# A change to a kernel

A Trainium2 kernel in raw Bass. Each change is traced through the code before it is run; then its result is given, and at the end why.

## The inputs

The reference program's inputs, by name, type and shape:

~~~text
L0_attn_x: float32 [1, 2048, 128]
L0_attn_Wq: float32 [128, 1024]
L0_attn_bq: float32 [1024]
L0_attn_Wk: float32 [128, 1024]
L0_attn_bk: float32 [1024]
L0_attn_Wv: float32 [128, 1024]
L0_attn_bv: float32 [1024]
L0_attn_Wo: float32 [1024, 128]
L0_attn_bo: float32 [128]
L0_ffn_gate_w: float32 [128, 8]
L0_ffn_w1: float32 [8, 128, 512]
L0_ffn_b1: float32 [8, 512]
L0_ffn_w2: float32 [8, 512, 128]
L0_ffn_b2: float32 [8, 128]
~~~

## The kernel

This version passes the check below. Parts that the changes do not touch are left out, as marked.

~~~python
import math
from contextlib import ExitStack
import numpy as np
import concourse.bass as bass
from concourse import mybir
ALU = mybir.AluOpType
ACT = mybir.ActivationFunctionType
F32 = mybir.dt.float32
F32R = mybir.dt.float32r
U32 = mybir.dt.uint32
P = 128
T, D = 2048, 128
H, DH = 16, 64
HD = H * DH
E, F = 8, 512
EPS = 1e-5
DEN_MIN = 1e-6
NC = T // P
SC = 4
NS = NC // SC
ST = SC * P
NP = H // 2
VW = DH + 1
CS = 2 * VW
GH = 4
NG = H // GH
FB = F // P
EJ = 2
QK_JOBS = 2 * NP
KN_JOBS = 2 * SC
# ... lines 31 to 36 stand in the diff
    with ExitStack() as ctx:
        def sb(name, shape, dt=F32):
            return ctx.enter_context(nc.sbuf_tensor(name, shape, dt))
        def sem(name):
            return ctx.enter_context(nc.semaphore(name))
        ps = ctx.enter_context(nc.psum_tensor("ps", [P, 8, 512], F32))
        x_sb = sb("x_sb", [P, NC, D])
        w_hi = [sb(f"w_hi{k}", [P, HD], F32R) for k in range(3)]
        w_lo = [sb(f"w_lo{k}", [P, HD], F32R) for k in range(3)]
        wo_sb = sb("wo_sb", [P, NP, D])
        gate_sb = sb("gate_sb", [P, E])
        gate_hi = sb("gate_hi", [P, E], F32R)
        gate_lo = sb("gate_lo", [P, E], F32R)
        brows = sb("brows", [2 * NP + E * FB, P])
        bcols = sb("bcols", [P, 2 * NP + E * FB])
        bv_all = sb("bv_all", [P, HD])
        bo_all = sb("bo_all", [P, D])
        b2_sb = sb("b2_sb", [E, D])
        rot = sb("rot", [P, 2, NC])
        mask = sb("mask", [P, 2 * P])
        ident = sb("ident", [P, P])
        iota = sb("iota", [P, E])
        neg_half = sb("neg_half", [P, NC])
        mv = sb("mv", [P, NC, 2])
        st6 = sb("st6", [P, NC, 6])
        rstd = sb("rstd", [P, NC])
        veps = sb("veps", [P, NC])
        xh = sb("xh", [P, SC, D])
        xT_hi = sb("xT_hi", [P, ST], F32R)
        xT_lo = sb("xT_lo", [P, ST], F32R)
        qT = sb("qT", [P, NP, ST])
        kT = sb("kT", [P, NP, ST])
        kn = sb("kn", [P, SC, HD])
        w_in = [kn[:, k, :] for k in range(3)]
        vb = sb("vb", [P, 2, HD // 2])
        vcs = sb("vcs", [P, SC, H, 2, VW])
        cs4 = sb("cs4", [P, 2, SC])
        am = sb("am", [P, 2, 2, 2 * P])
        state = sb("state", [P, NP, CS])
        tc = sb("tc", [P, 2, 2, GH // 2, VW])
        tcs = sb("tcs", [P, 2, H, VW])
        rden = sb("rden", [P, 2, H])
        dmax = sb("dmax", [P, 2, H])
        on = sb("on", [P, 2, H, DH])
        oT = sb("oT", [P, 2, NP, P])
        x2 = sb("x2", [P, SC, D])
# ... lines 83 to 86 left out
        yh = sb("yh", [P, SC, D])
        yT_hi = sb("yT_hi", [P, ST], F32R)
        yT_lo = sb("yT_lo", [P, ST], F32R)
        yTall = sb("yTall", [P, 2, T], F32R)
        lg = sb("lg", [P, SC, E])
        top = sb("top", [P, SC, E])
        idx = sb("idx", [P, SC, E], U32)
        idxf = sb("idxf", [P, SC, 2])
        holder = sb("holder", [P, 1])
        gap = sb("gap", [P, SC])
        th = sb("th", [P, SC])
        wts = sb("wts", [P, 2, SC])
        hot = sb("hot", [P, SC, E])
        comb = sb("comb", [P, SC, E])
        comb_all = sb("comb_all", [P, NC, E])
        combT = sb("combT", [E, SC, P])
        w1_in = sb("w1_in", [P, EJ, F])
        w1_hi = w_hi[0][:].rearrange("p (j f) -> p j f", j=EJ)
        w1_lo = w_lo[0][:].rearrange("p (j f) -> p j f", j=EJ)
        b1_now = sb("b1_now", [P, EJ * FB])
        w2_sb = sb("w2_sb", [P, EJ, FB, D])
        hT = qT[:].rearrange("p (a b) t -> p a b t", a=2)
        acc = x_sb
        x_in = [sem(f"x_in{k}") for k in range(NS)]
        c_in = sem("c_in")
        wl_in = [sem(f"wl_in{k}") for k in range(3)]
        brow_in = sem("brow_in")
        memsets = sem("memsets")
        bT_ps = sem("bT_ps")
        bT_ok = sem("bT_ok")
        whi_ok = sem("whi_ok")
# ... lines 118 to 124 stand in the diff
        xTlo_ok = sem("xTlo_ok")
        big_ps = sem("big_ps")
        big_ok = sem("big_ok")
        v_ps = sem("v_ps")
        v_add = sem("v_add")
        v_cos = sem("v_cos")
        v_sin = sem("v_sin")
        cs_ok = sem("cs_ok")
        vone = sem("vone")
        sc_ps = sem("sc_ps")
        am_ok = sem("am_ok")
        o_ps = sem("o_ps")
        tc_ok = sem("tc_ok")
        tcs_ok = sem("tcs_ok")
        st_ok = sem("st_ok")
        rden_ok = sem("rden_ok")
        on_ok = sem("on_ok")
        oT_ps = sem("oT_ps")
        oT_ok = sem("oT_ok")
        wo_ps = sem("wo_ps")
        x2_ok = sem("x2_ok")
        var2 = sem("var2")
        rstd2_ok = sem("rstd2_ok")
        yh_ok = sem("yh_ok")
        yT_ps = sem("yT_ps")
        yThi_ok = sem("yThi_ok")
        yTlo_ok = sem("yTlo_ok")
        yT_all = sem("yT_all")
        lg_ps = sem("lg_ps")
        gap_ok = sem("gap_ok")
        th_ok = sem("th_ok")
        comb_ok = sem("comb_ok")
        cT_ps = sem("cT_ps")
        cT_ok = sem("cT_ok")
        b2_ps = sem("b2_ps")
        acc0_ok = sem("acc0_ok")
        w1_load = [sem(f"w1_load{j}") for j in range(EJ)]
        w2_load = [sem(f"w2_load{j}") for j in range(EJ)]
        w1hi_ok = sem("w1hi_ok")
        w1lo_ok = sem("w1lo_ok")
        b1_ok = sem("b1_ok")
        h_ps = sem("h_ps")
        h_ok = sem("h_ok")
        y_ps = sem("y_ps")
        y_ok = sem("y_ok")
        stored = sem("stored")
        block = ctx.enter_context(nc.Block())
        f32 = lambda ap: ap.bitcast(F32)
        @block.sync
# ... lines 174 to 181 stand in the diff
            sp.dma_start(wo_sb[:], Wo.rearrange("(b p) n -> p b n", p=P)).then_inc(c_in, 16)
            for j in range(EJ):
                sp.dma_start(w1_in[:, j, :], w1[j]).then_inc(w1_load[j], 16)
                sp.dma_start(w2_sb[:, j, :, :], w2[j].rearrange("(b p) d -> p b d", p=P)).then_inc(w2_load[j], 16)
            with sp.Fori(1, E // EJ) as i:
                for j in range(EJ):
                    sp.wait_ge(w1hi_ok, i * EJ + (j + 1 - EJ))
                    sp.wait_ge(w1lo_ok, i * EJ + (j + 1 - EJ))
                    sp.dma_start(w1_in[:, j, :], w1[bass.ds(i * EJ + j, 1), :, :].rearrange("e d f -> d (e f)")
                                 ).then_inc(w1_load[j], 16)
                    sp.wait_ge(y_ps, i * STEPS + (j + 1 - EJ) * NS)
                    sp.dma_start(w2_sb[:, j, :, :], w2[bass.ds(i * EJ + j, 1), :, :].rearrange("e (b p) d -> p (e b) d", p=P)
                                 ).then_inc(w2_load[j], 16)
            ov = out.rearrange("a (c p) d -> p (a c) d", p=P)
            for k in range(NS):
                sp.wait_ge(y_ok, E * NS - NS + k + 1)
                sp.dma_start(ov[:, k * SC:(k + 1) * SC, :], acc[:, k * SC:(k + 1) * SC, :]).then_inc(stored, 16)
            sp.wait_ge(stored, 16 * NS)
        @block.gpsimd
        def _(pool):
            pool.memset(neg_half[:], -0.5).then_inc(memsets, 1)
            pool.memset(state[:], 0.0).then_inc(memsets, 1)
            pool.wait_ge(memsets, 2)
            for k in range(NS):
# ... lines 206 to 225 stand in the diff
            act.dma_start(brows[NP:2 * NP, :], bk.rearrange("(r p) -> r p", p=P)).then_inc(brow_in, 16)
            act.dma_start(brows[2 * NP:, :], b1.rearrange("e (b p) -> (e b) p", p=P)).then_inc(brow_in, 16)
            act.dma_start(ident[:], c_ident).then_inc(brow_in, 16)
            act.dma_start(rot[:], c_rot.rearrange("p (a c) -> p a c", a=2)).then_inc(c_in, 16)
            act.dma_start(mask[:], c_mask).then_inc(c_in, 16)
            act.dma_start(bv_all[:], bv.rearrange("(a n) -> a n", a=1).broadcast_to([P, HD])).then_inc(c_in, 16)
            act.dma_start(bo_all[:], bo.rearrange("(a n) -> a n", a=1).broadcast_to([P, D])).then_inc(c_in, 16)
# ... lines 233 to 254 stand in the diff
                                   ACT.Copy).then_inc(big_ok, 1)
                    act.wait_ge(v_add, i * V_JOBS + m + 1)
                    if m == 0:
                        act.wait_ge(cs_ok, i + 1)
# ... lines 259 to 270 stand in the diff
                    if n >= 2:
                        act.wait_ge(tcs_ok, i * GROUPS + n - 1)
                    act.activation(tc[:, n % 2, :, :, :],
# ... lines 274 to 288 stand in the diff
                for j in range(EJ):
                    act.wait_ge(w1_load[j], i * 16 + 16)
                    act.activation(w1_hi[:, j, :], w1_in[:, j, :], ACT.Copy).then_inc(w1hi_ok, 1)
                for n in range(STEPS):
                    j = n // NS
                    if n >= 2:
                        act.wait_ge(y_ps, i * STEPS + n - 1)
                    for b in range(FB):
                        act.wait_ge(h_ps, (i * STEPS + n) * FB + b + 1)
                        bank = (n * FB + b) % 4
                        act.activation(hT[:, n % 2, b, :], ps[:, bank, :], ACT.Gelu,
                                       bias=b1_now[:, j * FB + b:j * FB + b + 1]).then_inc(h_ok, 1)
# ... lines 301 to 443 stand in the diff
                    dve.wait_ge(w1hi_ok, i * EJ + j + 1)
                    dve.tensor_tensor(w1_lo[:, j, :], w1_in[:, j, :], f32(w1_hi[:, j, :]), ALU.subtract
                                      ).then_inc(w1lo_ok, 1)
                for n in range(STEPS):
                    j, s = n // NS, n % NS
                    dve.wait_ge(y_ps, i * STEPS + n + 1)
                    for c in range(SC):
                        k = s * SC + c
                        last = dve.scalar_tensor_tensor(
                            out=acc[:, k, :], in0=ps[:, 6 + n % 2, c * D:(c + 1) * D],
                            scalar=comb_all[:, k, bass.ds(i * EJ + j, 1)], in1=acc[:, k, :],
                            op0=ALU.mult, op1=ALU.add)
                    last.then_inc(y_ok, 1)
# ... lines 457 to 488 stand in the diff
                        pe.wait_ge(v_add, i * V_JOBS + m - 1)
                    split3(ps[:, 4 + m % 2, :], (xT_hi, xT_lo), (w_hi[2], w_lo[2]),
                           lambda t: t[:, c * P:(c + 1) * P], lambda t: t[:, half * 512:half * 512 + 512]
                           ).then_inc(v_ps, 1)
                    j = QK_JOBS + m
                    pe.wait_ge(big_ok, i * BIG_JOBS + j - 3)
                    for q in range(4):
# ... lines 496 to 586 stand in the diff
                def hidden(n):
                    j, s = n // NS, n % NS
                    if s == 0:
                        pe.wait_ge(w1lo_ok, i * EJ + j + 1)
                        pe.wait_ge(w1hi_ok, i * EJ + j + 1)
                    for b in range(FB):
                        k = n * FB + b
                        if k >= 4:
                            pe.wait_ge(h_ok, i * STEPS * FB + k - 3)
                        split3(ps[:, k % 4, :], (w1_hi, w1_lo), (0, 1),
                               lambda t: t[:, j, b * P:(b + 1) * P], lambda t: yTall[:, t, s * ST:(s + 1) * ST]
                               ).then_inc(h_ps, 1)
                def down(n):
                    j = n // NS
                    pe.wait_ge(h_ok, (i * STEPS + n + 1) * FB)
                    if n % NS == 0:
                        pe.wait_ge(w2_load[j], i * 16 + 16)
                    if n >= 2:
                        pe.wait_ge(y_ok, i * STEPS + n - 1)
                    for c in range(SC):
                        for b in range(FB):
                            last = mm(ps[:, 6 + n % 2, c * D:(c + 1) * D], hT[:, n % 2, b, c * P:(c + 1) * P],
                                      w2_sb[:, j, b, :], start=(b == 0), stop=(b == FB - 1))
                    last.then_inc(y_ps, 1)
                for n in range(STEPS + 1):
# ... lines 612 to 618 left out
def shape_constants():
    angles = np.float32(math.pi / (2.0 * T)) * np.arange(T, dtype=np.float32)
    rot = np.stack([np.cos(angles), np.sin(angles)]).astype(np.float32)
    rot = np.ascontiguousarray(rot.reshape(2, NC, P).transpose(2, 0, 1).reshape(P, 2 * NC))
    mask = np.tile(np.triu(np.ones((P, P), np.float32)), (1, 2))
    iota = np.tile(np.arange(E, dtype=np.float32), (P, 1))
    return {"c_rot": rot, "c_mask": mask, "c_ident": np.eye(P, dtype=np.float32), "c_iota": iota}
def kernel(**inputs):
# ... lines 627 to 633 left out
    out = nc.dram_tensor("out", (1, T, D), F32, kind="ExternalOutput").ap()
# ... lines 635 to 637 left out
~~~

## The check

Each version is built for the chip and then run in the instruction-level simulator with its race detector on. The run must end, and the outputs must be finite and agree with the reference within bounds. A version can fail by a data race, a semaphore race, a deadlock, NaN or inf, wrong values, a read of memory that it has not written, or a refusal by the build. The simulator fills memory that was never written with NaN and refuses most reads of bytes that still belong to an earlier tile. The race detector takes semaphore waits and drains, with what follows from them, as order. Queue order serves between TensorE's matmuls and transposes, except in the row-tile case below; on another engine it does not order a compute instruction's write after an earlier compute instruction's read, whatever the distance. It also counts as data races, when nothing orders them, two engines on one PSUM bank and 32-partition quadrant, reads included; two matmuls from different row tiles of one tiling mode into one bank and quadrant; and two Pool instructions in which different Q7 cores both read or both write the same 16 partitions, the cores being counted from each operand's start partition. A wait on an engine's compute instruction covers its earlier compute instructions. Most reads of SBUF or PSUM bytes last written under another tensor's name are refused, padding included.

## Change 1, to the kernel above

~~~diff
--- before.py
+++ after.py
@@ -31,6 +31,7 @@
 BIG_JOBS = QK_JOBS + KN_JOBS
 V_JOBS = 2 * SC
 GROUPS = SC * NG
+YT_AT, TANH_AT = 11, 2
 STEPS = EJ * NS
 def moe_block(nc, x, Wq, bq, Wk, bk, Wv, bv, Wo, bo, gate_w, w1, b1, w2, b2,
               c_rot, c_mask, c_ident, c_iota, out):
@@ -118,7 +119,17 @@
         wlo_ok = sem("wlo_ok")
         var1 = sem("var1")
         rstd1_ok = sem("rstd1_ok")
-        dve_step = sem("dve_step")
+        bn1_ok = sem("bn1_ok")
+        mv1_ok = sem("mv1_ok")
+        x2_open = sem("x2_open")
+        dmax_ok = sem("dmax_ok")
+        bn2_ok = sem("bn2_ok")
+        mv2_ok = sem("mv2_ok")
+        lg_ok = sem("lg_ok")
+        top_ok = sem("top_ok")
+        idx_ok = sem("idx_ok")
+        wts_ok = sem("wts_ok")
+        hot_ok = sem("hot_ok")
         xh_ok = sem("xh_ok")
         xT_ps = sem("xT_ps")
         xThi_ok = sem("xThi_ok")
@@ -174,8 +185,8 @@
         def _(sp):
             xv = x.rearrange("a (c p) d -> p (a c) d", p=P)
             sp.dma_start(x_sb[:, 0:SC, :], xv[:, 0:SC, :]).then_inc(x_in[0], 16)
+            sp.dma_start(w_in[1], Wk).then_inc(wl_in[1], 16)
             sp.dma_start(w_in[0], Wq).then_inc(wl_in[0], 16)
-            sp.dma_start(w_in[1], Wk).then_inc(wl_in[1], 16)
             sp.dma_start(w_in[2], Wv).then_inc(wl_in[2], 16)
             for k in range(1, NS):
                 sp.dma_start(x_sb[:, k * SC:(k + 1) * SC, :], xv[:, k * SC:(k + 1) * SC, :]).then_inc(x_in[k], 16)
@@ -206,20 +217,29 @@
                 pool.wait_ge(var1, k + 1)
                 pool.tensor_tensor(rstd[:, k * SC:(k + 1) * SC], veps[:, k * SC:(k + 1) * SC],
                                    neg_half[:, 0:SC], ALU.pow).then_inc(rstd1_ok, 1)
-            with pool.Fori(0, NS) as i:
-                for c in range(SC):
-                    pool.wait_ge(rden_ok, i * SC + c + 1)
-                    if c >= 2:
-                        pool.wait_ge(oT_ps, i * 2 * SC + 2 * (c - 1))
-                    pool.tensor_tensor(on[:, c % 2, :, :], tcs[:, c % 2, :, 0:DH],
-                                       rden[:, c % 2, :, None].broadcast_to([P, H, DH]), ALU.mult
-                                       ).then_inc(on_ok, 1)
+            def normalise(i, c):
+                pool.wait_ge(rden_ok, i * SC + c + 1)
+                if c >= 2:
+                    pool.wait_ge(oT_ps, i * 2 * SC + 2 * (c - 1))
+                pool.tensor_tensor(on[:, c % 2, :, :], tcs[:, c % 2, :, 0:DH],
+                                   rden[:, c % 2, :, None].broadcast_to([P, H, DH]), ALU.mult
+                                   ).then_inc(on_ok, 1)
+            def tail(i):
                 pool.wait_ge(var2, i + 1)
                 pool.tensor_tensor(rstd2[:], veps2[:], neg_half[:, 0:SC], ALU.pow).then_inc(rstd2_ok, 1)
                 pool.wait_ge(yThi_ok, i + 1)
                 pool.tensor_copy(yTall[:, 0, bass.ds(i * ST, ST)], f32(yT_hi[:])).then_inc(yT_all, 1)
                 pool.wait_ge(yTlo_ok, i + 1)
                 pool.tensor_copy(yTall[:, 1, bass.ds(i * ST, ST)], f32(yT_lo[:])).then_inc(yT_all, 1)
+            for c in range(SC):
+                normalise(0, c)
+            with pool.Fori(1, NS) as i:
+                tail(i - 1)
+                for c in range(SC):
+                    if c < 2:
+                        pool.wait_ge(oT_ps, (i - 1) * 2 * SC + 2 * (c + SC - 1))
+                    normalise(i, c)
+            tail(NS - 1)
         @block.scalar
         def _(act):
             act.dma_start(brows[0:NP, :], bq.rearrange("(r p) -> r p", p=P)).then_inc(brow_in, 16)
@@ -233,22 +253,32 @@
             act.dma_start(gate_sb[:], gate_w).then_inc(c_in, 16)
             act.dma_start(b2_sb[:], b2).then_inc(c_in, 16)
             act.dma_start(iota[:], c_iota).then_inc(c_in, 16)
-            for k in range(3):
+            for k in (1, 0, 2):
                 act.wait_ge(wl_in[k], 16)
                 act.activation(w_hi[k][:], w_in[k], ACT.Copy).then_inc(whi_ok, 1)
-            act.wait_ge(bT_ps, 1)
-            act.activation(bcols[:], ps[:, 6, 0:2 * NP + E * FB], ACT.Copy).then_inc(bT_ok, 1)
+                if k == 1:
+                    act.wait_ge(bT_ps, 1)
+                    act.activation(bcols[:], ps[:, 6, 0:2 * NP + E * FB], ACT.Copy).then_inc(bT_ok, 1)
+                    act.wait_ge(xT_ps, 1)
+                    act.activation(xT_hi[:], ps[:, 4, :], ACT.Copy).then_inc(xThi_ok, 1)
             act.wait_ge(c_in, 16 * 8)
             act.activation(gate_hi[:], gate_sb[:], ACT.Copy).then_inc(whi_ok, 1)
             act.wait_ge(bT_ok, 1)
-            with act.Fori(0, NS) as i:
-                act.wait_ge(xT_ps, i + 1)
-                act.activation(xT_hi[:], ps[:, 7, :], ACT.Copy).then_inc(xThi_ok, 1)
+            def turn_out(i, c):
+                for half in range(2):
+                    act.wait_ge(oT_ps, i * 2 * SC + 2 * c + half + 1)
+                    act.activation(oT[:, c % 2, half * 4:half * 4 + 4, :],
+                                   ps[:, 6 + half, :].rearrange("p (a b) -> p a b", b=P), ACT.Copy
+                                   ).then_inc(oT_ok, 1)
+            def front(i, tail):
                 for j in range(QK_JOBS):
                     act.wait_ge(big_ps, i * BIG_JOBS + j + 1)
                     dst = (kT if j < NP else qT)[:, j % NP, :]
                     col = (NP if j < NP else 0) + j % NP
                     act.activation(dst, ps[:, j % 4, :], ACT.Relu, bias=bcols[:, col:col + 1]).then_inc(big_ok, 1)
+                    if tail and j == YT_AT:
+                        act.wait_ge(yT_ps, i)
+                        act.activation(yT_hi[:], ps[:, 6, :], ACT.Copy).then_inc(yThi_ok, 1)
                 for m in range(KN_JOBS):
                     act.wait_ge(big_ps, i * BIG_JOBS + QK_JOBS + m + 1)
                     act.activation(kn[:, m // 2, (m % 2) * 512:(m % 2) * 512 + 512], ps[:, (QK_JOBS + m) % 4, :],
@@ -259,12 +289,13 @@
                     act.activation(vcs[:, m // 2, (m % 2) * 8:(m % 2) * 8 + 8, 0, 0:DH],
                                    vb[:, m % 2, :].rearrange("p (h d) -> p h d", d=DH), ACT.Copy,
                                    scale=cs4[:, 0, m // 2:m // 2 + 1]).then_inc(v_cos, 1)
-                def turn_out(c):
-                    for half in range(2):
-                        act.wait_ge(oT_ps, i * 2 * SC + 2 * c + half + 1)
-                        act.activation(oT[:, c % 2, half * 4:half * 4 + 4, :],
-                                       ps[:, 6 + half, :].rearrange("p (a b) -> p a b", b=P), ACT.Copy
-                                       ).then_inc(oT_ok, 1)
+                    if tail and m == TANH_AT:
+                        act.wait_ge(gap_ok, i)
+                        act.activation(th[:], gap[:], ACT.Tanh, scale=0.5).then_inc(th_ok, 1)
+            def comb_turned(i):
+                act.wait_ge(cT_ps, i + 1)
+                act.activation(combT[:], ps[0:E, 7, :].rearrange("p (a b) -> p a b", b=P), ACT.Copy).then_inc(cT_ok, 1)
+            def attention(i, tail):
                 for n in range(GROUPS):
                     c, g = n // NG, n % NG
                     act.wait_ge(o_ps, i * GROUPS + n + 1)
@@ -274,15 +305,24 @@
                                    ps[:, 2 + 2 * (n % 2):4 + 2 * (n % 2), 0:2 * CS]
                                    .rearrange("p a (b s v) -> p a b s v", b=2, s=2)[:, :, :, 0, :],
                                    ACT.Copy, scale=cs4[:, 0, c:c + 1]).then_inc(tc_ok, 1)
+                    if tail and n == 0:
+                        comb_turned(i - 1)
                     if g == 2 and c >= 1:
-                        turn_out(c - 1)
-                turn_out(SC - 1)
-                act.wait_ge(yT_ps, i + 1)
-                act.activation(yT_hi[:], ps[:, 6, :], ACT.Copy).then_inc(yThi_ok, 1)
-                act.wait_ge(gap_ok, i + 1)
-                act.activation(th[:], gap[:], ACT.Tanh, scale=0.5).then_inc(th_ok, 1)
-                act.wait_ge(cT_ps, i + 1)
-                act.activation(combT[:], ps[0:E, 7, :].rearrange("p (a b) -> p a b", b=P), ACT.Copy).then_inc(cT_ok, 1)
+                        turn_out(i, c - 1)
+            front(0, False)
+            attention(0, False)
+            with act.Fori(1, NS) as i:
+                turn_out(i - 1, SC - 1)
+                act.wait_ge(xT_ps, i + 1)
+                act.activation(xT_hi[:], ps[:, 4, :], ACT.Copy).then_inc(xThi_ok, 1)
+                front(i, True)
+                attention(i, True)
+            turn_out(NS - 1, SC - 1)
+            act.wait_ge(yT_ps, NS)
+            act.activation(yT_hi[:], ps[:, 6, :], ACT.Copy).then_inc(yThi_ok, 1)
+            act.wait_ge(gap_ok, NS)
+            act.activation(th[:], gap[:], ACT.Tanh, scale=0.5).then_inc(th_ok, 1)
+            comb_turned(NS - 1)
             with act.Fori(0, E // EJ) as i:
                 act.activation(b1_now[:], bcols[:, bass.ds(i * EJ * FB + 2 * NP, EJ * FB)], ACT.Copy).then_inc(b1_ok, 1)
                 act.wait_ge(b1_ok, i + 1)
@@ -301,143 +341,195 @@
                 act.wait_ge(h_ok, i * STEPS * FB + STEPS * FB)
         @block.vector
         def _(dve):
-            steps = [0]
-            def link(ins):
-                steps[0] += 1
-                ins.then_inc(dve_step, 1)
-                dve.wait_ge(dve_step, steps[0])
-            for k in range(NS):
+            def norm1_stats(k):
                 dve.wait_ge(x_in[k], 16)
                 for c in range(k * SC, (k + 1) * SC):
                     last = dve.bn_stats(st6[:, c, :], x_sb[:, c, :])
-                link(last)
+                last.then_inc(bn1_ok, 1)
+                dve.wait_ge(bn1_ok, k + 1)
                 for c in range(k * SC, (k + 1) * SC):
                     last = dve.bn_aggr(mv[:, c, :], st6[:, c, :])
-                link(last)
+                last.then_inc(mv1_ok, 1)
+                dve.wait_ge(mv1_ok, k + 1)
                 dve.tensor_scalar(veps[:, k * SC:(k + 1) * SC], mv[:, k * SC:(k + 1) * SC, 1], EPS, None, ALU.add
                                   ).then_inc(var1, 1)
-                if k < 3:
-                    dve.wait_ge(whi_ok, k + 1)
-                    dve.tensor_tensor(w_lo[k][:], w_in[k], f32(w_hi[k][:]), ALU.subtract).then_inc(wlo_ok, 1)
-            dve.wait_ge(whi_ok, 4)
-            dve.tensor_tensor(gate_lo[:], gate_sb[:], f32(gate_hi[:]), ALU.subtract).then_inc(wlo_ok, 1)
-            dve.wait_ge(rstd1_ok, NS)
-            dve.wait_ge(memsets, 2)
-            base = steps[0]
-            per = 0
-            with dve.Fori(0, NS) as i:
-                inner = [0]
-                PER = 12
-                def chain(ins):
-                    inner[0] += 1
-                    ins.then_inc(dve_step, 1)
-                    dve.wait_ge(dve_step, i * PER + base + inner[0])
+            def normed(i):
                 for c in range(SC):
                     dve.tensor_scalar(xh[:, c, :], x_sb[:, bass.ds(i * SC + c, 1), :].rearrange("p a d -> p (a d)"),
                                       mv[:, bass.ds(i * SC + c, 1), 0], rstd[:, bass.ds(i * SC + c, 1)],
                                       ALU.subtract, ALU.mult).then_inc(xh_ok, 1)
+            def low_half(k, count):
+                dve.wait_ge(whi_ok, count)
+                dve.tensor_tensor(w_lo[k][:], w_in[k], f32(w_hi[k][:]), ALU.subtract).then_inc(wlo_ok, 1)
+            def angles(i):
                 dve.tensor_copy(cs4[:], rot[:, :, bass.ds(i * SC, SC)]).then_inc(cs_ok, 1)
-                dve.wait_ge(xT_ps, i + 1)
+            def x_low(i):
                 dve.wait_ge(xThi_ok, i + 1)
-                dve.tensor_tensor(xT_lo[:], ps[:, 7, :], f32(xT_hi[:]), ALU.subtract).then_inc(xTlo_ok, 1)
+                dve.tensor_tensor(xT_lo[:], ps[:, 4, :], f32(xT_hi[:]), ALU.subtract).then_inc(xTlo_ok, 1)
+            def ones_columns(i):
                 dve.wait_ge(cs_ok, i + 1)
                 for c in range(SC):
                     for s in range(2):
                         last = dve.tensor_copy(vcs[:, c, :, s, DH], cs4[:, s, c:c + 1].broadcast_to([P, H]))
                 last.then_inc(vone, 1)
-                for m in range(V_JOBS):
-                    dve.wait_ge(v_ps, i * V_JOBS + m + 1)
-                    if m >= 2:
-                        dve.wait_ge(v_cos, i * V_JOBS + m - 1)
-                        dve.wait_ge(v_sin, i * V_JOBS + m - 1)
-                    dve.tensor_tensor(vb[:, m % 2, :], ps[:, 4 + m % 2, :], bv_all[:, (m % 2) * 512:(m % 2) * 512 + 512],
-                                      ALU.add).then_inc(v_add, 1)
-                    dve.wait_ge(v_add, i * V_JOBS + m + 1)
-                    dve.tensor_scalar(vcs[:, m // 2, (m % 2) * 8:(m % 2) * 8 + 8, 1, 0:DH],
-                                      vb[:, m % 2, :].rearrange("p (h d) -> p h d", d=DH),
-                                      cs4[:, 1, m // 2:m // 2 + 1], None, ALU.mult).then_inc(v_sin, 1)
-                def masked(n):
-                    dve.wait_ge(sc_ps, i * GROUPS + n + 1)
-                    if n >= 2:
-                        dve.wait_ge(o_ps, i * GROUPS + n - 1)
-                    dve.tensor_tensor(am[:, n % 2, :, :], ps[:, 0:2, 0:2 * P],
-                                      mask[:, None, :].broadcast_to([P, 2, 2 * P]), ALU.mult).then_inc(am_ok, 1)
-                def taken(n):
-                    c, g = n // NG, n % NG
-                    ob = ps[:, 2 + 2 * (n % 2):4 + 2 * (n % 2), :]
-                    if g == 0 and c >= 2:
-                        dve.wait_ge(on_ok, i * SC + c - 1)
-                    dve.wait_ge(tc_ok, i * GROUPS + n + 1)
-                    dve.tensor_tensor(state[:, 2 * g:2 * g + 2, :], ob[:, :, 2 * CS:3 * CS],
-                                      state[:, 2 * g:2 * g + 2, :], ALU.add).then_inc(st_ok, 1)
-                    for r in range(2):
-                        last = dve.scalar_tensor_tensor(
-                            out=tcs[:, c % 2, g * GH + r:(g + 1) * GH:2, :],
-                            in0=ob[:, r, 0:2 * CS].rearrange("p (b s v) -> p b s v", b=2, s=2)[:, :, 1, :],
-                            scalar=cs4[:, 1, c:c + 1], in1=tc[:, n % 2, r, :, :],
-                            op0=ALU.mult, op1=ALU.add)
-                    last.then_inc(tcs_ok, 1)
-                    if g == NG - 1:
-                        dve.wait_ge(tcs_ok, i * GROUPS + n + 1)
-                        chain(dve.tensor_scalar(dmax[:, c % 2, :], tcs[:, c % 2, :, DH], DEN_MIN, None, ALU.max))
-                        dve.reciprocal(rden[:, c % 2, :], dmax[:, c % 2, :]).then_inc(rden_ok, 1)
-                def residual(c):
-                    dve.wait_ge(wo_ps, i * SC + c + 1)
-                    dve.tensor_tensor(x2[:, c, :], ps[:, 7, 0:D], x2[:, c, :], ALU.add).then_inc(x2_ok, 1)
-                chain(dve.tensor_tensor(x2[:], x_sb[:, bass.ds(i * SC, SC), :],
-                                        bo_all[:, None, :].broadcast_to([P, SC, D]), ALU.add))
-                for n in range(GROUPS + 1):
-                    if n < GROUPS:
-                        masked(n)
-                    if n >= 1:
-                        taken(n - 1)
-                    if n % NG == 3 and n >= NG:
-                        residual(n // NG - 1)
-                residual(SC - 1)
+            def values(i, m):
+                dve.wait_ge(v_ps, i * V_JOBS + m + 1)
+                if m >= 2:
+                    dve.wait_ge(v_cos, i * V_JOBS + m - 1)
+                    dve.wait_ge(v_sin, i * V_JOBS + m - 1)
+                dve.tensor_tensor(vb[:, m % 2, :], ps[:, 4 + m % 2, :], bv_all[:, (m % 2) * 512:(m % 2) * 512 + 512],
+                                  ALU.add).then_inc(v_add, 1)
+                dve.wait_ge(v_add, i * V_JOBS + m + 1)
+                dve.tensor_scalar(vcs[:, m // 2, (m % 2) * 8:(m % 2) * 8 + 8, 1, 0:DH],
+                                  vb[:, m % 2, :].rearrange("p (h d) -> p h d", d=DH),
+                                  cs4[:, 1, m // 2:m // 2 + 1], None, ALU.mult).then_inc(v_sin, 1)
+            def masked(i, n):
+                dve.wait_ge(sc_ps, i * GROUPS + n + 1)
+                if n >= 2:
+                    dve.wait_ge(o_ps, i * GROUPS + n - 1)
+                dve.tensor_tensor(am[:, n % 2, :, :], ps[:, 0:2, 0:2 * P],
+                                  mask[:, None, :].broadcast_to([P, 2, 2 * P]), ALU.mult).then_inc(am_ok, 1)
+            def taken(i, n):
+                c, g = n // NG, n % NG
+                ob = ps[:, 2 + 2 * (n % 2):4 + 2 * (n % 2), :]
+                if g == 0 and c >= 2:
+                    dve.wait_ge(on_ok, i * SC + c - 1)
+                dve.wait_ge(tc_ok, i * GROUPS + n + 1)
+                dve.tensor_tensor(state[:, 2 * g:2 * g + 2, :], ob[:, :, 2 * CS:3 * CS],
+                                  state[:, 2 * g:2 * g + 2, :], ALU.add).then_inc(st_ok, 1)
+                for r in range(2):
+                    last = dve.scalar_tensor_tensor(
+                        out=tcs[:, c % 2, g * GH + r:(g + 1) * GH:2, :],
+                        in0=ob[:, r, 0:2 * CS].rearrange("p (b s v) -> p b s v", b=2, s=2)[:, :, 1, :],
+                        scalar=cs4[:, 1, c:c + 1], in1=tc[:, n % 2, r, :, :],
+                        op0=ALU.mult, op1=ALU.add)
+                last.then_inc(tcs_ok, 1)
+                if g == NG - 1:
+                    dve.wait_ge(tcs_ok, i * GROUPS + n + 1)
+                    dve.tensor_scalar(dmax[:, c % 2, :], tcs[:, c % 2, :, DH], DEN_MIN, None, ALU.max
+                                      ).then_inc(dmax_ok, 1)
+                    dve.wait_ge(dmax_ok, i * SC + c + 1)
+                    dve.reciprocal(rden[:, c % 2, :], dmax[:, c % 2, :]).then_inc(rden_ok, 1)
+            def residual(i, c):
+                dve.wait_ge(wo_ps, i * SC + c + 1)
+                dve.tensor_tensor(x2[:, c, :], ps[:, 7, 0:D], x2[:, c, :], ALU.add).then_inc(x2_ok, 1)
+            def norm2(i):
+                residual(i, SC - 1)
                 dve.wait_ge(x2_ok, i * SC + SC)
+                dve.memset(holder[:], 0.0)
                 for c in range(SC):
                     last = dve.bn_stats(st62[:, c, :], x2[:, c, :])
-                chain(last)
+                last.then_inc(bn2_ok, 1)
+                dve.wait_ge(bn2_ok, i + 1)
                 dve.memset(holder[:], 0.0)
                 for c in range(SC):
                     last = dve.bn_aggr(mv2[:, c, :], st62[:, c, :])
-                chain(last)
+                last.then_inc(mv2_ok, 1)
+                dve.wait_ge(mv2_ok, i + 1)
                 dve.tensor_scalar(veps2[:], mv2[:, :, 1], EPS, None, ALU.add).then_inc(var2, 1)
+            def normed2(i):
                 dve.wait_ge(rstd2_ok, i + 1)
                 for c in range(SC):
                     last = dve.tensor_scalar(yh[:, c, :], x2[:, c, :], mv2[:, c, 0:1], rstd2[:, c:c + 1],
                                              ALU.subtract, ALU.mult)
                 last.then_inc(yh_ok, 1)
-                dve.wait_ge(yT_ps, i + 1)
+            def y_low(i):
                 dve.wait_ge(yThi_ok, i + 1)
                 dve.tensor_tensor(yT_lo[:], ps[:, 6, :], f32(yT_hi[:]), ALU.subtract).then_inc(yTlo_ok, 1)
+            def best_two(i):
                 dve.wait_ge(lg_ps, i + 1)
-                chain(dve.tensor_copy(lg[:], ps[:, 7, 0:SC * E].rearrange("p (c e) -> p c e", e=E)))
+                dve.tensor_copy(lg[:], ps[:, 7, 0:SC * E].rearrange("p (c e) -> p c e", e=E)).then_inc(lg_ok, 1)
+                dve.wait_ge(lg_ok, i + 1)
                 dve.memset(holder[:], 0.0)
                 for c in range(SC):
                     last = dve.max(top[:, c, :], lg[:, c, :])
-                chain(last)
+                last.then_inc(top_ok, 1)
+                dve.wait_ge(top_ok, i + 1)
                 dve.tensor_tensor(gap[:], top[:, :, 0], top[:, :, 1], ALU.subtract).then_inc(gap_ok, 1)
                 for c in range(SC):
                     last = dve.max_index(idx[:, c, :], top[:, c, :], lg[:, c, :])
-                chain(last)
+                last.then_inc(idx_ok, 1)
+                dve.wait_ge(idx_ok, i + 1)
                 dve.tensor_copy(idxf[:], idx[:, :, 0:2])
+            def combine(i):
                 dve.wait_ge(th_ok, i + 1)
                 dve.tensor_scalar(wts[:, 0, :], th[:], 0.5, 0.5, ALU.mult, ALU.add)
-                chain(dve.tensor_scalar(wts[:, 1, :], th[:], -0.5, 0.5, ALU.mult, ALU.add))
-                for c in range(SC):
-                    last = dve.tensor_scalar(hot[:, c, :], iota[:], idxf[:, c, 1:2], wts[:, 1, c:c + 1],
-                                             ALU.is_equal, ALU.mult)
+                dve.tensor_scalar(wts[:, 1, :], th[:], -0.5, 0.5, ALU.mult, ALU.add).then_inc(wts_ok, 1)
+                dve.wait_ge(wts_ok, i + 1)
+                for c in range(SC):
+                    dve.tensor_scalar(hot[:, c, :], iota[:], idxf[:, c, 1:2], wts[:, 1, c:c + 1],
+                                      ALU.is_equal, ALU.mult)
                     last = dve.tensor_scalar(comb[:, c, :], iota[:], idxf[:, c, 0:1], wts[:, 0, c:c + 1],
                                              ALU.is_equal, ALU.mult)
-                chain(last)
+                last.then_inc(hot_ok, 1)
+                dve.wait_ge(hot_ok, i + 1)
                 dve.tensor_tensor(comb[:], comb[:], hot[:], ALU.add).then_inc(comb_ok, 1)
                 dve.wait_ge(comb_ok, i + 1)
                 dve.tensor_copy(comb_all[:, bass.ds(i * SC, SC), :], comb[:])
+            def open_sum(i):
                 dve.wait_ge(b2_ps, i + 1)
                 dve.tensor_tensor(acc[:, bass.ds(i * SC, SC), :], ps[:, 6, :].rearrange("p (c d) -> p c d", d=D),
                                   x2[:], ALU.add).then_inc(acc0_ok, 1)
-                assert inner[0] == PER, inner[0]
+            def open_residual(i):
+                dve.tensor_tensor(x2[:], x_sb[:, bass.ds(i * SC, SC), :],
+                                  bo_all[:, None, :].broadcast_to([P, SC, D]), ALU.add).then_inc(x2_open, 1)
+            def attention(i, tail):
+                for n in range(GROUPS + 1):
+                    if n < GROUPS:
+                        masked(i, n)
+                    if n == 1:
+                        if tail:
+                            open_sum(i - 1)
+                            dve.wait_ge(acc0_ok, i)
+                        open_residual(i)
+                        if not tail:
+                            for k in range(1, NS):
+                                norm1_stats(k)
+                    if n >= 1:
+                        taken(i, n - 1)
+                    if n % NG == 3 and n >= NG:
+                        if n // NG == 1:
+                            dve.wait_ge(x2_open, i + 1)
+                        residual(i, n // NG - 1)
+            norm1_stats(0)
+            low_half(1, 1)
+            dve.wait_ge(rstd1_ok, 1)
+            normed(0)
+            low_half(0, 2)
+            x_low(0)
+            low_half(2, 3)
+            dve.wait_ge(whi_ok, 4)
+            dve.tensor_tensor(gate_lo[:], gate_sb[:], f32(gate_hi[:]), ALU.subtract).then_inc(wlo_ok, 1)
+            angles(0)
+            ones_columns(0)
+            for m in range(V_JOBS):
+                values(0, m)
+            dve.wait_ge(memsets, 2)
+            attention(0, False)
+            dve.wait_ge(rstd1_ok, NS)
+            with dve.Fori(1, NS) as i:
+                normed(i)
+                angles(i)
+                x_low(i)
+                norm2(i - 1)
+                ones_columns(i)
+                normed2(i - 1)
+                y_low(i - 1)
+                values(i, 0)
+                values(i, 1)
+                best_two(i - 1)
+                values(i, 2)
+                values(i, 3)
+                combine(i - 1)
+                for m in range(4, V_JOBS):
+                    values(i, m)
+                attention(i, True)
+            norm2(NS - 1)
+            normed2(NS - 1)
+            y_low(NS - 1)
+            best_two(NS - 1)
+            combine(NS - 1)
+            open_sum(NS - 1)
             dve.wait_ge(acc0_ok, NS)
             with dve.Fori(0, E // EJ) as i:
                 for j in range(EJ):
@@ -457,32 +549,37 @@
         @block.tensor
         def _(pe):
             mm = pe.matmul
-            pe.wait_ge(brow_in, 16 * 4)
-            pe.transpose(ps[:, 6, 0:2 * NP + E * FB], brows[:], ident[0:2 * NP + E * FB, 0:2 * NP + E * FB]
-                         ).then_inc(bT_ps, 1)
-            pe.wait_ge(bT_ok, 1)
-            pe.wait_ge(c_in, 16 * 8)
             def split3(o, a, b, part_a, part_b):
                 mm(o, part_a(a[0]), part_b(b[0]), start=True, stop=False)
                 mm(o, part_a(a[0]), part_b(b[1]), start=False, stop=False)
                 return mm(o, part_a(a[1]), part_b(b[0]), start=False, stop=True)
-            with pe.Fori(0, NS) as i:
+            def turn_x(i):
                 for c in range(SC):
                     pe.wait_ge(xh_ok, i * SC + c + 1)
-                    last = pe.transpose(ps[:, 7, c * P:(c + 1) * P], xh[:, c, :], ident[:])
+                    last = pe.transpose(ps[:, 4, c * P:(c + 1) * P], xh[:, c, :], ident[:])
                 last.then_inc(xT_ps, 1)
+            def front(i, tail):
                 pe.wait_ge(xThi_ok, i + 1)
                 pe.wait_ge(xTlo_ok, i + 1)
                 for j in range(QK_JOBS):
                     w = 1 if j < NP else 0
-                    if j == 0:
-                        pe.wait_ge(whi_ok, 4)
-                        pe.wait_ge(wlo_ok, 4)
+                    if not tail and j % NP == 0:
+                        pe.wait_ge(whi_ok, 1 + j // NP)
+                        pe.wait_ge(wlo_ok, 1 + j // NP)
                     if j >= 4:
                         pe.wait_ge(big_ok, i * BIG_JOBS + j - 3)
                     b = j % NP
                     split3(ps[:, j % 4, :], (w_hi[w], w_lo[w]), (xT_hi, xT_lo),
                            lambda t: t[:, b * P:(b + 1) * P], lambda t: t[:]).then_inc(big_ps, 1)
+                    if tail and j == 2:
+                        project(i - 1, SC - 1)
+                    if tail and j == YT_AT:
+                        turn_y(i - 1)
+                if tail:
+                    gate(i - 1)
+                else:
+                    pe.wait_ge(whi_ok, 4)
+                    pe.wait_ge(wlo_ok, 4)
                 for m in range(V_JOBS):
                     c, half = m // 2, m % 2
                     if m >= 2:
@@ -496,91 +593,116 @@
                         last = pe.transpose(ps[:, j % 4, q * P:(q + 1) * P],
                                             kT[:, half * 4 + q, c * P:(c + 1) * P], ident[:])
                     last.then_inc(big_ps, 1)
+                    if tail and m == V_JOBS - 1:
+                        turn_comb(i - 1)
                 pe.wait_ge(big_ok, i * BIG_JOBS + BIG_JOBS)
                 pe.wait_ge(v_add, i * V_JOBS + V_JOBS)
-                def scores(n):
-                    c, g = n // NG, n % NG
-                    if n >= 1:
-                        pe.wait_ge(am_ok, i * GROUPS + n)
-                    for h in range(g * GH, (g + 1) * GH):
-                        r = slice(64 * (h % 2), 64 * (h % 2) + 64)
-                        col = (h % GH) // 2 * P
-                        last = mm(ps[:, h % 2, col:col + P], kT[r, h // 2, c * P:(c + 1) * P],
-                                  qT[r, h // 2, c * P:(c + 1) * P], start=True, stop=True)
-                    last.then_inc(sc_ps, 1)
-                def outputs(n):
-                    c, g = n // NG, n % NG
-                    pe.wait_ge(am_ok, i * GROUPS + n + 1)
-                    if n >= 2:
-                        pe.wait_ge(tcs_ok, i * GROUPS + n - 1)
-                        pe.wait_ge(st_ok, i * GROUPS + n - 1)
-                    if c >= 1:
-                        pe.wait_ge(st_ok, i * GROUPS + n - NG + 1)
-                    if g == 0:
-                        pe.wait_ge(v_cos, i * V_JOBS + 2 * c + 2)
-                        pe.wait_ge(v_sin, i * V_JOBS + 2 * c + 2)
-                        pe.wait_ge(vone, i + 1)
-                    for h in range(g * GH, (g + 1) * GH):
-                        q, r = h % GH // 2, h % 2
-                        mm(ps[:, 2 + 2 * (n % 2) + r, q * CS:(q + 1) * CS], am[:, n % 2, r, q * P:(q + 1) * P],
-                           vcs[:, c, h, :, :].rearrange("p s v -> p (s v)"), start=(q == 0), stop=False,
-                           skip_group_check=True)
-                    for h in range(g * GH, (g + 1) * GH):
-                        q, r = h % GH // 2, h % 2
-                        rows = slice(64 * r, 64 * r + 64)
-                        mm(ps[:, 2 + 2 * (n % 2) + r, q * CS:(q + 1) * CS], qT[rows, h // 2, c * P:(c + 1) * P],
-                           state[rows, h // 2, :], start=False, stop=True, skip_group_check=True)
-                    for h in range(g * GH, (g + 1) * GH):
-                        q, r = h % GH // 2, h % 2
-                        last = mm(ps[64 * r:64 * r + 64, 2 + 2 * (n % 2) + q, 2 * CS:3 * CS],
-                                  kn[:, c, h * DH:(h + 1) * DH], vcs[:, c, h, :, :].rearrange("p s v -> p (s v)"),
-                                  start=True, stop=True, skip_group_check=True)
-                    last.then_inc(o_ps, 1)
-                def turn_out(c):
-                    pe.wait_ge(on_ok, i * SC + c + 1)
-                    for half in range(2):
-                        if half == 1 and c >= 1:
-                            pe.wait_ge(x2_ok, i * SC + c)
-                        for q in range(4):
-                            pr = half * 4 + q
-                            last = pe.transpose(ps[:, 6 + half, q * P:(q + 1) * P],
-                                                on[:, c % 2, 2 * pr:2 * pr + 2, :].rearrange("p h d -> p (h d)"),
-                                                ident[:])
-                        last.then_inc(oT_ps, 1)
-                def project(c):
-                    pe.wait_ge(oT_ok, i * 2 * SC + 2 * c + 2)
-                    for pr in range(NP):
-                        last = mm(ps[:, 7, 0:D], oT[:, c % 2, pr, :], wo_sb[:, pr, :], start=(pr == 0), stop=(pr == NP - 1))
-                    last.then_inc(wo_ps, 1)
-                for n in range(GROUPS + 1):
-                    if n < GROUPS:
-                        scores(n)
-                    if n >= 1:
-                        outputs(n - 1)
-                    if n % NG == 2 and n >= NG:
-                        turn_out(n // NG - 1)
-                    if n % NG == 3 and n >= NG:
-                        project(n // NG - 1)
-                turn_out(SC - 1)
-                project(SC - 1)
+            def scores(i, n):
+                c, g = n // NG, n % NG
+                if n >= 1:
+                    pe.wait_ge(am_ok, i * GROUPS + n)
+                for h in range(g * GH, (g + 1) * GH):
+                    r = slice(64 * (h % 2), 64 * (h % 2) + 64)
+                    col = (h % GH) // 2 * P
+                    last = mm(ps[:, h % 2, col:col + P], kT[r, h // 2, c * P:(c + 1) * P],
+                              qT[r, h // 2, c * P:(c + 1) * P], start=True, stop=True)
+                last.then_inc(sc_ps, 1)
+            def outputs(i, n):
+                c, g = n // NG, n % NG
+                pe.wait_ge(am_ok, i * GROUPS + n + 1)
+                if n >= 2:
+                    pe.wait_ge(tcs_ok, i * GROUPS + n - 1)
+                    pe.wait_ge(st_ok, i * GROUPS + n - 1)
+                if c >= 1:
+                    pe.wait_ge(st_ok, i * GROUPS + n - NG + 1)
+                if g == 0:
+                    pe.wait_ge(v_cos, i * V_JOBS + 2 * c + 2)
+                    pe.wait_ge(v_sin, i * V_JOBS + 2 * c + 2)
+                    pe.wait_ge(vone, i + 1)
+                vh = lambda h: vcs[:, c, h, :, :].rearrange("p s v -> p (s v)")
+                for h in range(g * GH, (g + 1) * GH):
+                    q, r = h % GH // 2, h % 2
+                    mm(ps[:, 2 + 2 * (n % 2) + r, q * CS:(q + 1) * CS], am[:, n % 2, r, q * P:(q + 1) * P],
+                       vh(h), start=(q == 0), stop=False, skip_group_check=True)
+                for h in range(g * GH, (g + 1) * GH):
+                    q, r = h % GH // 2, h % 2
+                    rows = slice(64 * r, 64 * r + 64)
+                    mm(ps[:, 2 + 2 * (n % 2) + r, q * CS:(q + 1) * CS], qT[rows, h // 2, c * P:(c + 1) * P],
+                       state[rows, h // 2, :], start=False, stop=True, skip_group_check=True)
+                for h in range(g * GH, (g + 1) * GH):
+                    q, r = h % GH // 2, h % 2
+                    last = mm(ps[64 * r:64 * r + 64, 2 + 2 * (n % 2) + q, 2 * CS:3 * CS],
+                              kn[:, c, h * DH:(h + 1) * DH], vh(h), start=True, stop=True, skip_group_check=True)
+                last.then_inc(o_ps, 1)
+            def turn_out(i, c):
+                pe.wait_ge(on_ok, i * SC + c + 1)
+                for half in range(2):
+                    if half == 1 and c >= 1:
+                        pe.wait_ge(x2_ok, i * SC + c)
+                    for q in range(4):
+                        pr = half * 4 + q
+                        last = pe.transpose(ps[:, 6 + half, q * P:(q + 1) * P],
+                                            on[:, c % 2, 2 * pr:2 * pr + 2, :].rearrange("p h d -> p (h d)"),
+                                            ident[:])
+                    last.then_inc(oT_ps, 1)
+            def project(i, c):
+                pe.wait_ge(oT_ok, i * 2 * SC + 2 * c + 2)
+                for pr in range(NP):
+                    last = mm(ps[:, 7, 0:D], oT[:, c % 2, pr, :], wo_sb[:, pr, :], start=(pr == 0), stop=(pr == NP - 1))
+                last.then_inc(wo_ps, 1)
+            def turn_y(i):
                 pe.wait_ge(yh_ok, i + 1)
                 for c in range(SC):
                     last = pe.transpose(ps[:, 6, c * P:(c + 1) * P], yh[:, c, :], ident[:])
                 last.then_inc(yT_ps, 1)
+            def gate(i):
                 pe.wait_ge(yThi_ok, i + 1)
                 pe.wait_ge(yTlo_ok, i + 1)
                 for c in range(SC):
                     last = split3(ps[:, 7, c * E:(c + 1) * E], (yT_hi, yT_lo), (gate_hi, gate_lo),
                                   lambda t: t[:, c * P:(c + 1) * P], lambda t: t[:])
                 last.then_inc(lg_ps, 1)
+            def turn_comb(i):
                 pe.wait_ge(comb_ok, i + 1)
                 for c in range(SC):
                     last = pe.transpose(ps[0:E, 7, c * P:(c + 1) * P], comb[:, c, :], ident[:])
                 last.then_inc(cT_ps, 1)
+            def biases(i):
                 pe.wait_ge(cT_ok, i + 1)
                 for c in range(SC):
                     last = mm(ps[:, 6, c * D:(c + 1) * D], combT[:, c, :], b2_sb[:], start=True, stop=True)
                 last.then_inc(b2_ps, 1)
+            def attention(i, tail):
+                for n in range(GROUPS + 1):
+                    if n < GROUPS:
+                        scores(i, n)
+                    if n >= 1:
+                        outputs(i, n - 1)
+                    if tail and n == 1:
+                        biases(i - 1)
+                    if n % NG == 2 and n >= NG:
+                        if n // NG == 1 and tail:
+                            pe.wait_ge(acc0_ok, i)
+                        turn_out(i, n // NG - 1)
+                    if n % NG == 3 and n >= NG:
+                        project(i, n // NG - 1)
+            turn_x(0)
+            pe.wait_ge(brow_in, 16 * 4)
+            pe.transpose(ps[:, 6, 0:2 * NP + E * FB], brows[:], ident[0:2 * NP + E * FB, 0:2 * NP + E * FB]
+                         ).then_inc(bT_ps, 1)
+            front(0, False)
+            attention(0, False)
+            with pe.Fori(1, NS) as i:
+                turn_x(i)
+                turn_out(i - 1, SC - 1)
+                front(i, True)
+                attention(i, True)
+            turn_out(NS - 1, SC - 1)
+            project(NS - 1, SC - 1)
+            turn_y(NS - 1)
+            gate(NS - 1)
+            turn_comb(NS - 1)
+            biases(NS - 1)
             pe.wait_ge(acc0_ok, NS)
             pe.wait_ge(yT_all, 2 * NS)
             with pe.Fori(0, E // EJ) as i:
~~~

### Trace

1. Hunks in order.
- Constants: YT_AT = 11 and TANH_AT = 2 are added.
- Semaphores: `dve_step` is replaced by eleven named ones.
- Sync: Wk is loaded before Wq.
- Pool: `normalise` and `tail` are split, with `tail(i - 1)` now at the head of trip i.
- Scalar start: weight order is (1, 0, 2); bcols and the first xT_hi come after w_hi[1]; xT moves from bank 7 to bank 4.
- Scalar loop: `front`, `attention`, the last `turn_out`, yT_hi, tanh and combT of slice i-1 go inside trip i.
- Vector: the same interleaving, with counts on named semaphores; norm1_stats(1..3) moves into attention(0).
- Tensor start: the waits on `brow_in`, `bT_ok` and `c_in` at the head are removed; `turn_x(0)` comes first, then `pe.wait_ge(brow_in, 16 * 4)` and the bias transpose.
- Tensor loop: split in the same way over banks 4, 6 and 7.

2. Named Vector semaphores. `bn1_ok` gets one increment per k, waited at k+1, with k = 0 before attention and 1, 2, 3 inside it. `dmax_ok` gets one per chunk, waited at `i * SC + c + 1`: 1, 5, 16 for first, second-slice and last. `bn2_ok`, `mv2_ok`, `lg_ok`, `top_ok`, `idx_ok`, `wts_ok` and `hot_ok` get one per slice, waited at i+1. Each has one incrementing engine, so no wait can be met by a different increment.

3. Bank 4 now takes xT. Who read it last? Group 15 has n%2 = 1 and uses banks 4 and 5. `turn_x(i)` waits `xh_ok` ≥ i*4+1, incremented by Vector's `normed(i)`, which follows `taken(i-1, 15)`. That waited `tc_ok`, so Scalar's read is over too, and Vector's own earlier reads are covered. V job 0 then overwrites bank 4, after PE's `xThi_ok` and `xTlo_ok` waits. Ordered.

4. Bank 6 at trip i = 1. `turn_out(0, 3)` fills 6 and 7, and Scalar reads both before `oT_ok` = 8. `project(0, 3)` after j = 2 waits 8, then writes bank 7. `turn_y(0)` after j = 11 writes bank 6 behind that. `gate(0)` writes bank 7 after `yTlo_ok` ≥ 1, which Vector increments behind `residual(0, 3)`. `turn_comb(0)` waits `comb_ok`, behind the lg copy. `biases(0)` waits `cT_ok` ≥ 1 and writes bank 6, whose yT readers finished before gate. `turn_out(1, 0)` at n = 6 waits `acc0_ok` ≥ 1. No collision between engines turns up there.

5. Can the interleaving hang? Trip 1: Vector runs normed, angles, x_low, then waits `wo_ps` ≥ 4. PE reaches project after three QK jobs, and Scalar has done turn_out and xT_hi first. Vector's normed2 waits `rstd2_ok`, which Pool's tail(0) gives from `var2`. PE turn_y waits `yh_ok`; Scalar takes yT_hi after its job 11, already issued. Vector does values 0 and 1, then best_two, after gate. Scalar at m = 2 waits `v_add` ≥ 8+3; Vector's values(1, 2) stands after best_two, so `gap_ok` is there and tanh runs. Vector values(1, 3) needs `v_cos` ≥ 8+2, available. combine gives `comb_ok` before m = 4, whose `v_cos` ≥ 8+3 Scalar supplies before tanh. Trip 3 has the same shape, and the epilogue uses counts of NS. No cycle.

6. Moved reads of yT_hi. Does Scalar overwrite yT_hi (slice 1, trip 2) while Pool copies slice 0? Pool's tail(0) precedes normalise(1, 0); its `on_ok` leads through PE's `oT_ps` to Scalar. A wait on a Pool instruction covers its earlier ones, so this is ordered. yT_lo is ordered likewise, through tcs and on_ok.

7. First-slice weights. PE at j = 0 waits whi_ok ≥ 1 and wlo_ok ≥ 1: Wk, matching w = 1. At j = 8 it waits 2: Wq. Before V it waits 4, including the gate. Scalar's kn writes overlay w_in, but their big_ps comes after PE's wlo_ok ≥ 4, so low_half's reads are done. The removed `c_in` wait: Scalar still waits `16 * 8` before whi_ok 4, and both PE and Vector wait on that before wo_sb, rot and mask are used. This closes by the chain.

8. The removed `brow_in` wait at PE's head. `ident` is written by `act.dma_start(ident[:], c_ident).then_inc(brow_in, 16)`. Its first reader is now `turn_x(0)`: `pe.transpose(ps[:, 4, c * P:(c + 1) * P], xh[:, c, :], ident[:])`, placed before `pe.wait_ge(brow_in, 16 * 4)`. Does `xh_ok` ≥ 1 carry that DMA's completion?
- xh_ok comes from normed(0). Vector had waited x_in[0] ≥ 16 (Sync DMA), bn1_ok, mv1_ok, whi_ok ≥ 1 and rstd1_ok ≥ 1.
- rstd1_ok comes from Pool, which waited memsets and var1.
- whi_ok 1 comes from Scalar's w_hi[1] copy, which waited only wl_in[1] ≥ 16, another Sync DMA.
- Scalar issued the ident DMA earlier, but issuing is not landing. The Trainium skill's DMA page says only the full completion count shows that data has landed, and that nothing orders DMAs across engines. No `brow_in` wait stands anywhere in this chain.

So the DMA write of ident and the TensorE read of ident are unordered, for c = 0 through 3. The old code waited 16 * 4 first.

9. What would appear in memory? Before the transpose, the x slice (256 KiB), Wk (512 KiB), statistics, pow and w_lo[1] must pass, while ident is a 64 KiB transfer queued early. The bytes have probably landed by then, so NaN from unwritten ident is unlikely; the missing order remains regardless of timing. The bias transpose itself follows the wait.

10. Remaining start-up accesses. Bank 6 with bcols is read before Scalar's relu jobs, whose big_ok PE waits on before turn_out(0, 0). `bT_ok` is still waited by Scalar before front. x2: `open_residual(i)` follows `acc0_ok` ≥ i, and residual(0) waits `x2_open`. These are ordered.

11. Weighing: the one fault found is the read of `ident` in `turn_x(0)` ahead of the `brow_in` wait. It has no order on any schedule and is met in the first PE instructions. A read of unwritten bytes is possible only if that DMA were late. The forecast is a data race on `ident` between the Scalar-queue DMA and TensorE.

Verdict before the run: it fails with a data race (chance of passing: 4 in 100).

### Result

The version failed with a data race.

~~~text
RaceCondition: Single-core race (core 0)
READ(ident) without proper synchronization with prior op WRITE(ident) that updates brow_in to 64, but this READ only waited on brow_in >= 0. The prior op is SDMA packets on HWDGE queue of Activation (qActDynamicHW) engines 0,1,2,3,4,5,6,7,8,9,10,11,12,13,14,15 (#3 on engine 0).
Prior Instruction I-207 : ACT DMACopy out=[dt.float32@ident_set:[[128, 128], [1, 128]]] in=[dt.float32@c_ident_set:[[128, 128], [1, 128]]] queue=qActDynamicHW mode=Copy oob_is_err=True cce_op=AluOpType.bypass single_packet=False ant_dge_precooked=True  update:S[brow_in]+=16
Current Instruction I-1821 :  PE Matmult wait:S[xh_ok]>=1 out=[dt.float32@ps_set+2048:[[4096, 128], [1, 128]]] in=[dt.float32@ident_set:[[128, 128], [1, 128]], dt.float32@xh_set:[[512, 128], [1, 128]]] start_tensor_calc=True stop_tensor_calc=True is_transpose=True tile_size=(128, 128) tile_position=(0, 0) 
~~~

## Trying a fix

Step 8 found this fault: I-1821, the first transpose of `turn_x(0)`, waits only `xh_ok` >= 1, while I-207's write of `ident` completes `brow_in` at 64. The existing full-count wait must precede `turn_x(0)`; there it covers all later `ident` reads on TensorE.

~~~diff
--- before.py
+++ after.py
@@ -687,6 +687,6 @@
                     if n % NG == 3 and n >= NG:
                         project(i, n // NG - 1)
+            pe.wait_ge(brow_in, 16 * 4)
             turn_x(0)
-            pe.wait_ge(brow_in, 16 * 4)
             pe.transpose(ps[:, 6, 0:2 * NP + E * FB], brows[:], ident[0:2 * NP + E * FB, 0:2 * NP + E * FB]
                          ).then_inc(bT_ps, 1)
~~~

Four DMAs raise `brow_in` by 16 each, so 64 means that `brows` and `ident` have both landed before any transpose. Scalar issues those four before its first wait, so the moved wait adds no cycle. The bias transpose still follows in bank 6, apart from bank 4, and the new order of slices is kept. The remaining risk is a second fault that this early race hid in the interleaved slices; the recounted bank and buffer reuses show none. Chance of passing: 91 in 100.

The patched version passed the check.

The run confirms that the missing order on `ident` was the one fault the check met; the patched version was not run on a chip. Moving one wait cures it and keeps the rest of the change. It also makes `turn_x(0)` wait for the `brows` loads, which it does not read. A wait by Vector for `brow_in` >= 64 before `normed(0)` would carry the order too; that form was not run.

## Why change 1 failed

The rule that decides the case is in the Trainium skill's DMA page: a DMA's data is known to have landed only at the full increment of its completion semaphore, so issuing it does not order an engine's later read after its write. Before the change, `pe.wait_ge(brow_in, 16 * 4)` stood ahead of every TensorE transpose. With `turn_x(0)` ahead of that wait, the transpose could on a chip use an incomplete `ident`; nothing guarantees that the transfer lands in time.

The trace in hindsight. The forecast was right. Step 8 decided it: it followed `xh_ok` back through Vector, Pool and Scalar, found no `brow_in` wait, and named the same DMA and reader as the message. Step 9's "probably landed" is a timing guess that no run tests, since the message reports order and not late data. The patched version keeps the interleaved slices and passes, which settles, for the simulator, the doubts about banks, `yT_hi` and deadlock in steps 3 to 6. The trace forecast no second fault, and none appeared.

To carry over. When work is hoisted above a start-up wait, list every operand it reads, constants such as an identity included, and follow each one's DMA completion semaphore to the reader; that the same engine issued the DMA before compute work in the chain gives no order.
